# A change to a kernel

A Trainium2 kernel in Tile for eight cores. Each change is traced through the code before it is run; then its result is given, and at the end why.

## The inputs

From the reference program:

~~~python
kernel_name = 'mk_seq_postln_d2_jaxref_r8_9d0209'
~~~

The reference program's inputs, by name, type and shape, before any split over the cores:

~~~text
L0_attn_input: bfloat16 [8, 512, 128]
L0_attn_qkv: bfloat16 [128, 3, 16, 64]
L0_attn_q_bias: bfloat16 [16, 64]
L0_attn_positional: bfloat16 [32, 16, 64]
L0_attn_out_kernel: bfloat16 [1024, 128]
L0_attn_out_bias: bfloat16 [128]
L0_ffn_Wg: bfloat16 [128, 8]
L0_ffn_bg: bfloat16 [8]
L0_ffn_W1: bfloat16 [8, 128, 256]
L0_ffn_b1: bfloat16 [8, 256]
L0_ffn_W2: bfloat16 [8, 256, 128]
L0_ffn_b2: bfloat16 [8, 128]
L1_attn_wq: bfloat16 [128, 128]
L1_attn_bq: bfloat16 [128]
L1_attn_wk: bfloat16 [128, 128]
L1_attn_bk: bfloat16 [128]
L1_attn_wv: bfloat16 [128, 128]
L1_attn_bv: bfloat16 [128]
L1_attn_wo: bfloat16 [128, 128]
L1_attn_bo: bfloat16 [128]
L1_attn_wfq: bfloat16 [128, 128]
L1_attn_bfq: bfloat16 [128]
L1_attn_wfg: bfloat16 [128, 128]
L1_attn_bfg: bfloat16 [128]
L1_attn_up: bfloat16 [16, 1, 8]
L1_attn_uz: bfloat16 [16, 1, 8]
L1_ffn_gate_w: bfloat16 [128, 8]
L1_ffn_w1: bfloat16 [8, 128, 512]
L1_ffn_w2: bfloat16 [8, 512, 128]
~~~

## The kernel

This version passes the check below. Parts that the changes do not touch are left out, as marked.

~~~python
import ml_dtypes
import numpy as np
from concourse import bass, mybir
F32 = mybir.dt.float32
BF = mybir.dt.bfloat16
AF = mybir.ActivationFunctionType
ALU = mybir.AluOpType
AX = mybir.AxisListType
S_W = (3.0 * 128 * 16 * 64) ** (-0.25)
S_O = S_W * (1024 * 128) ** (-0.25)
EPS = 1e-5
CORES = ("core_a", "core_b", "hbm")
def input_shard_spec():
    return {"L0_attn_input": (CORES, None, None)}
def _const_tables():
    s, f = 512, 16
    i = np.arange(f, dtype=np.float64)
    w = 1250.0 ** (-(2 * i) / 32.0)
    t = np.arange(s, dtype=np.float64)
    ang = w[:, None] * t[None, :]
    sn, cs = np.sin(ang), np.cos(ang)
    amp = np.sqrt(2.0) * 32.0 ** (-0.5) / S_W
# ... lines 23 to 53 left out
def kernel(tc, ins, outs, stage=None):
    nc = tc.nc
    out = outs[0]
    V, A, G, T, SP = nc.vector, nc.scalar, nc.gpsimd, nc.tensor, nc.sync
    MAN = {mybir.EngineType.PE, mybir.EngineType.Activation, mybir.EngineType.DVE}
# ... lines 59 to 66 left out
    zero_d = nc.inline_tensor(np.zeros((128, 512), ml_dtypes.bfloat16), name="zeros")
    lt_d = nc.inline_tensor(np.array([[-1.0 if r < c else 0.0 for r in range(8)] for c in range(8)], np.float32), name="lt")
    cst = tc.sbuf_pool(name="cst", bufs=1)
    with cst as C, tc.sbuf_pool(name="wk", bufs=2) as W, tc.psum_pool(name="ps", bufs=2) as PS:
        made = {}
        def ct(shape, dt, name):
            if name not in made:
                made[name] = C.tile(shape, dt, name=name, tag=name)
            return made[name]
        def misc(shape, dt=F32):
            return PS.tile(shape, dt, name="m", tag="m", bufs=4)
# ... lines 78 to 99 left out
        def kt_fill(p0, p1, eng):
            for two in range(2):
                lo = 64 * (1 - two)
                eng.dma_start(out=kk4[lo:lo + 64, p0:p1, two, :], in_=kt_d[:, :].unsqueeze(1).to_broadcast([64, p1 - p0, 512]))
# ... lines 104 to 156 left out
        def late_loads(after):
            for dst in (kkz[0:1, 0, 0:1], f1[0:1, 0, 0:1], f2[0:1, 0, 0, 0:1]):
                G.tensor_copy(dst, after)
            SP.dma_start(out=kkz[:], in_=zero_d[:, :].unsqueeze(1).to_broadcast([128, 16, 512]))
            SP.dma_start(out=f1[:], in_=ins["L1_ffn_w1"][:, :, :].rearrange("e d f -> d e f"))
            SP.dma_start(out=f2[:], in_=ins["L1_ffn_w2"][:, :, :].rearrange("e (f u) d -> f e u d", u=4))
        def tb(name, rows=128):
            o, n = off[name]
            return tabs[0:rows, o:o + n]
# ... lines 166 to 189 left out
        def wq_transposes(hf):
            ps = misc([128, 4, 128], BF)
            for p in range(4):
                T.transpose(ps[:, p, :], wq[:, (4 * hf + p) * 128:(4 * hf + p + 1) * 128], ident)
            V.tensor_copy(wqT[:, 4 * hf:4 * hf + 4, :], ps[:])
        def wq_copies(hf):
            for two, a in ((0, 0), (1, 3)):
                d, x = wqr[:, 4 * hf:4 * hf + 4, a, :], wq3[:, 4 * hf:4 * hf + 4, two, :]
                if hf:
                    G.tensor_copy(d, x)
                else:
                    A.activation(d, x, AF.Copy)
        def wq_fold(p0, p1):
            ps = misc([128, p1 - p0, 128])
            for p in range(p0, p1):
                T.matmul(ps[:, p - p0, :], lhsT=wqT[:, p, :], rhs=ppbd[:, p, :], start=True, stop=True)
            V.tensor_copy(wqr[:, p0:p1, 1:3, :].rearrange("x p a h -> x p (a h)"), ps[:])
        def start():
            wm = misc([128, 128])
            def warm0(n):
                for _ in range(n):
                    T.matmul(wm[:], lhsT=onesb[:, 0:128], rhs=onesb[:, 0:128], start=True, stop=True)
# ... lines 212 to 230 left out
        def start_bias():
            ps = misc([128, 8])
            for p in range(8):
                T.matmul(ps[64:128, p:p + 1], lhsT=ppbd[:, p, 0:64], rhs=vcb[:, p:p + 1], start=True, stop=True)
                T.matmul(ps[0:64, p:p + 1], lhsT=ppbd[:, p, 64:128], rhs=vcb[:, p:p + 1], start=True, stop=True)
            V.tensor_scalar(bqr[64:128, :, 0], ps[64:128, :], 1.0 / S_W, None, ALU.mult)
            V.tensor_scalar(bqr[0:64, :, 1], ps[0:64, :], 1.0 / S_W, None, ALU.mult)
            V.tensor_scalar(bqr[0:64, :, 0], vcb[0:64, :], 1.0 / S_W, None, ALU.mult)
            V.tensor_scalar(bqr[64:128, :, 1], vcb[64:128, :], 1.0 / S_W, None, ALU.mult)
# ... lines 240 to 243 left out
        def vproj(half, j):
            ps = misc([128, 512])
            T.matmul(ps[:], lhsT=xT[:, j * 128:(j + 1) * 128], rhs=wv[:, half * 512:(half + 1) * 512], start=True, stop=True)
            A.activation(vx[j][:, half * 8:half * 8 + 8, 0:64], ps[:].rearrange("t (n h) -> t n h", h=64), AF.Copy)
        def qproj(n, h, mid=None):
            p, two, c = n // 2, n % 2, slice(256 * h, 256 * h + 256)
            ps = misc([128, 256])
            T.matmul(ps[:], lhsT=wqr[:, p, 2 * two:2 * two + 2, :].rearrange("x a h -> x (a h)"), rhs=xT[:, c], start=True, stop=True)
            if mid:
                mid()
            V.scalar_tensor_tensor(qr[:, n, c], ps[:], bqr[:, p, two:two + 1], tqs[two][:, c], ALU.add, ALU.mult)
        def kproj(p):
# ... lines 256 to 262 left out
            ks = W.tile([128, 512], BF, name="ks", tag="ks", bufs=2)
            A.activation(ks[:, lo:512], ps[:], AF.Copy)
            G.tensor_copy(kk[64:128, 2 * p + 1, :], ks[64:128, :])
            lo = 256 if p == 0 else 0
            V.tensor_copy(kk[0:64, 2 * p, lo:512], ks[0:64, lo:512])
        def score(dst, n, j, q0, q1):
            T.matmul(dst, lhsT=kk[:, n, j * 128:(j + 1) * 128], rhs=qr[:, n, q0:q1], start=True, stop=True)
        def causal(ap_list, pattern):
            G.affine_select(ap_list, ap_list, pattern=pattern, compare_op=ALU.is_ge, fill=0.0, base=0, channel_multiplier=-1)
        SC = S_W / 8.0
        units = [(0, n) for n in range(16)] + [(2, n) for n in range(16)] + [(3, n) for n in range(16)]
        def s0(u, P0):
            i, n = u
            s = P0.tile([128, 512], F32, name="S0", tag="S0", bufs=2)
            if i == 0:
                score(s[:, 0:256], n, 0, 0, 256)
                score(s[:, 256:384], n, 1, 128, 256)
            else:
                for j in range(i + 1):
                    score(s[:, j * 128:(j + 1) * 128], n, j, i * 128, (i + 1) * 128)
            return s
        def exp0(u, s):
            i, n = u
            w = 512 if i == 3 else 384
            pt = W.tile([128, 512], BF, name=("pta", "", "ptb", "ptc")[i], tag="pt", bufs=6)
            A.activation(pt[:, 0:w], s[:, 0:w], AF.Exp, scale=SC)
            if i == 0:
                causal(pt[:, 0:384].rearrange("k (c b) -> k c b", b=128)[:, 0:3:2, :], [[0, 2], [1, 128]])
            else:
                causal(pt[:, i * 128:(i + 1) * 128], [[1, 128]])
            return pt
        def pv0(u, pt, st, P0):
            i, n = u
            if i == 0:
                if n % 2 == 0:
                    st["o"] = P0.tile([128, 2, 2, 65], F32, name="o0", tag="o0", bufs=2)
# ... lines 299 to 306 left out
            else:
                if n % 4 == 0:
                    st["o"] = P0.tile([128, 4, 65], F32, name="o0", tag="o0", bufs=2)
# ... lines 310 to 312 left out
                if n % 4 == 3:
                    V.reciprocal(rl[:, i, n - 3:n + 1], o[:, :, 64])
                    V.tensor_tensor(osb[:, i, n - 3:n + 1, :], o[:, :, 0:64],
                                    rl[:, i, n - 3:n + 1].unsqueeze(2).to_broadcast([128, 4, 64]), ALU.mult)
        bg = []
        def advance():
            for g in list(bg):
                if next(g, "end") == "end":
                    bg.remove(g)
        def unsafe(rs, shape):
            b0 = ct(shape, F32, "x2o_2")
            b1_ = ct(shape, F32, "x2o_3")
            bad = ct([128, 1], F32, "uns2")
            badb = ct([128, 1], BF, "uns3")
            V.tensor_scalar(b0[:], rs, 1e-25, None, ALU.is_lt)
            V.scalar_tensor_tensor(b1_[:], rs, 1e20, b0[:], ALU.is_gt, ALU.add, accum_out=bad[:])
            V.tensor_copy(badb[:], bad[:])
            return badb
        def rows(s, scale, vs, d, dst):
            mx = W.tile([128, 1], F32, name="mx", tag="mx", bufs=2)
            V.tensor_reduce(mx[:], s, AX.X, ALU.max)
            V.tensor_scalar(mx[:], mx[:], -scale, None, ALU.mult)
            pr = W.tile([128, 512], BF, name="pr", tag="pt", bufs=6)
# ... lines 336 to 339 left out
            pt = W.tile([128, 4, 128], BF, name="prT", tag="pt", bufs=6)
# ... lines 341 to 344 left out
            lr = W.tile([128, 1], F32, name="lr", tag="lr", bufs=2)
            V.reciprocal(lr[:], o[:, d:d + 1])
            V.tensor_scalar(dst, o[:, 0:d], lr[:], None, ALU.mult)
        K = {}
# ... lines 349 to 384 left out
            G.memset(bvo[:], 0.0)
            one1 = onesb[0:1, 0:1]
            ps = misc([1, 2, 128])
            T.matmul(ps[:, 0, :], lhsT=vb[:, 0:1], rhs=w1s["wfq"][:], start=True, stop=False)
            T.matmul(ps[:, 0, :], lhsT=vb[:, 0:1], rhs=w1s["wfg"][:], start=False, stop=False)
            T.matmul(ps[:, 0, :], lhsT=one1, rhs=r1["bfq"][:], start=False, stop=False)
            T.matmul(ps[:, 0, :], lhsT=one1, rhs=r1["bfg"][:], start=False, stop=True)
            T.matmul(ps[:, 1, :], lhsT=vb[:, 2:3], rhs=w1s["wo"][:], start=True, stop=False)
            T.matmul(ps[:, 1, :], lhsT=one1, rhs=r1["bo"][:], start=False, stop=True)
            V.tensor_copy(bc_row[:], ps[:, 0, :])
            V.tensor_copy(bvo[0:1, :], ps[:, 1, :])
            yield
            upz = ct([128, 2, 16], BF, "upz")
            up1 = ct([128, 2, 16], BF, "up1")
            for k in range(2):
                G.tensor_scalar(upz[:, k, :], tb("m16"), vcol[:, 11 + k:12 + k], -2.0, ALU.mult, ALU.mult)
                G.tensor_scalar(up1[:, k, :], tb("m16"), vcol[:, 11 + k:12 + k], None, ALU.mult)
            yield
            bqk = ct([128, 8], F32, "bqk")
            ps = misc([128, 8])
            for k in range(2):
                for a in range(4):
                    T.matmul(ps[:, 4 * k + a:4 * k + a + 1], lhsT=bpad[:, k, a, :, :].rearrange("o g r -> o (g r)"), rhs=one1, start=True, stop=True)
            V.tensor_scalar(bqk[:, 0:4], ps[:, 0:4], 8.0 ** -0.5, None, ALU.mult)
            V.tensor_copy(bqk[:, 4:8], ps[:, 4:8])
            yield
            G.tensor_scalar(wqp[:, :, :, 0:8], w1s["wq"][:].rearrange("x (a g d) -> x a g d", a=4, g=4), 8.0 ** -0.5, None, ALU.mult)
            G.tensor_copy(wkp[:, :, :, 0:8], w1s["wk"][:].rearrange("x (a g d) -> x a g d", a=4, g=4))
            kcb = ct([128, 4, 512], BF, "kcb")
            K.update(kcb=kcb, bgB=bgB, wqp=wqp, wkp=wkp, cf=cf, xb=xb, b1T=b1T, wc=wc, wgl=wgl,
                     bc_row=bc_row, bvo=bvo, upz=upz, up1=up1, bqk=bqk)
            for _ in range(6):
                yield
            for a in range(4):
                V.tensor_scalar(kcb[:, a, :], tb("kc"), bqk[:, 4 + a:5 + a], None, ALU.add)
                yield
        def stats(pre, mv):
            st = W.tile([128, 6], F32, name="st", tag="st", bufs=4)
            V.bn_stats(st[:], pre)
            V.bn_aggr(mv, st[:])
        def rstd(rs, var):
            A.activation(rs, var, AF.Ln, bias=epsc[:])
            A.activation(rs, rs, AF.Exp, scale=-0.5)
        x1 = ct([128, 4, 128], F32, "x1")
        x2 = ct([128, 4, 128], F32, "x2")
        x2b = ct([128, 4, 128], BF, "x2b")
        x3 = ct([128, 4, 128], F32, "x3")
        x2T = ct([128, 512], BF, "x2T")
        xs = ct([128, 3], F32, "xs")
        kk1 = ct([128, 4, 512], BF, "kk1")
        x2q = x2T[:].rearrange("x (p i) -> x i p", i=4)
        def to_rows(i):
            SP.dma_start(out=x3[32 * i:32 * i + 32, :, :], in_=x2[:, i, :])
        def post0(tl, act, pad=True):
            nt, N, c0, tag = len(tl), 128 * len(tl), 128 * tl[0], f"_{tl[0]}"
            mv = ct([128, nt, 2], F32, "mv" + tag)
            rs = ct([128, nt], F32, "rs" + tag)
            for k, i in enumerate(tl):
                ot = W.tile([128, 8, 128], BF, name="ot", tag="ot", bufs=2)
                ps = misc([128, 8, 128], BF)
                for c in range(8):
                    T.transpose(ps[:, c, :], osb[:, i, 2 * c:2 * c + 2, :].rearrange("t n h -> t (n h)"), ident)
                yield
                if act(k):
                    A.activation(ot[:], ps[:], AF.Copy)
                else:
                    V.tensor_copy(ot[:], ps[:])
                yield
                ps = misc([128, 128])
                for c in range(8):
                    T.matmul(ps[:], lhsT=ot[:, c, :], rhs=wo0[:, c, :], start=c == 0, stop=c == 7)
                yield
                V.scalar_tensor_tensor(x1[:, i, :], ps[:], S_O, K["xb"][:, i, :], ALU.mult, ALU.add)
                stats(x1[:, i, :], mv[:, k, :])
            yield
            rstd(rs[:], mv[:, :, 1])
            yield
            for k, i in enumerate(tl):
                V.tensor_scalar(x1[:, i, :], x1[:, i, :], mv[:, k, 0:1], rs[:, k:k + 1], ALU.subtract, ALU.mult)
            yield
            xt16 = ct([128, N], BF, "xt16" + tag)
            xtl = ct([128, N], BF, "xtl" + tag)
            ps = misc([128, N])
            for k, i in enumerate(tl):
                T.transpose(ps[:, k * 128:(k + 1) * 128], x1[:, i, :], id32[:])
            yield
            A.activation(xt16[:], ps[:], AF.Copy)
            V.tensor_tensor(xtl[:], ps[:], xt16[:], ALU.subtract)
            yield
            def up(e0):
                hh = W.tile([128, 2, 2, N], BF, name="h", tag=f"hm{nt}", bufs=3)
                if nt == 2:
                    for e in (e0, e0 + 1):
                        ph = misc([128, 2, N])
                        for u in range(2):
                            T.matmul(ph[:, u, :], lhsT=w1[:, e, bass.ds(u, 128, step=2)], rhs=xt16[:], start=True, stop=True)
                        for u in range(2):
                            if act(e):
                                A.activation(hh[:, e - e0, u, :], ph[:, u, :], AF.Relu, bias=K["b1T"][:, u, e:e + 1])
                            else:
                                V.tensor_scalar(hh[:, e - e0, u, :], ph[:, u, :], K["b1T"][:, u, e:e + 1], 0.0, ALU.add, ALU.max)
                else:
                    ph = misc([128, 2, 2, N])
                    for e in (e0, e0 + 1):
                        for u in range(2):
                            T.matmul(ph[:, e - e0, u, :], lhsT=b1[:, bass.ds(u, 128, step=2)], rhs=sel[:, e, 0:N], start=True, stop=False)
                            T.matmul(ph[:, e - e0, u, :], lhsT=w1[:, e, bass.ds(u, 128, step=2)], rhs=xt16[:], start=False, stop=True)
                    if act(e0 // 2):
                        A.activation(hh[:], ph[:], AF.Relu)
                    else:
                        V.tensor_scalar(hh[:], ph[:], 0.0, None, ALU.max)
                return hh
            lg = misc([128, nt, 8])
            for k in range(nt):
                T.matmul(lg[:, k, :], lhsT=xt16[:, k * 128:(k + 1) * 128], rhs=wgb[:], start=True, stop=False)
                T.matmul(lg[:, k, :], lhsT=xtl[:, k * 128:(k + 1) * 128], rhs=wgb[:], start=False, stop=True)
            hs = {0: up(0)}
            lt = ct([128, nt, 8], F32, "lt" + tag)
            V.tensor_tensor(lt[:], lg[:], K["bgB"][:].unsqueeze(1).to_broadcast([128, nt, 8]), ALU.add)
            m8 = ct([128, nt, 8], F32, "m8" + tag)
            for k in range(nt):
                V.max(m8[:, k, :], lt[:, k, :])
            ee = ct([128, nt, 8], F32, "ee" + tag)
            V.tensor_tensor(ee[:], lt[:], m8[:, :, 0:1].to_broadcast([128, nt, 8]), ALU.subtract)
            yield
            A.activation(ee[:], ee[:], AF.Exp)
            hs[2] = up(2)
            yield
            cu = ct([128, nt, 8], F32, "cu" + tag)
            den = ct([128, nt], F32, "den" + tag)
            for k in range(nt):
                V.scalar_tensor_tensor(cu[:, k, :], lt[:, k, :], m8[:, k, 1:2], ee[:, k, :], ALU.is_ge, ALU.mult, accum_out=den[:, k:k + 1])
            V.reciprocal(den[:], den[:])
            V.tensor_tensor(cu[:], cu[:], den[:].unsqueeze(2).to_broadcast([128, nt, 8]), ALU.mult)
            def combine(e0, y):
                for e in (e0, e0 + 1):
                    for k, i in enumerate(tl):
                        if nt == 1 and e % 2 == 1:
                            if e == 1:
                                V.tensor_scalar(x2o[:], y[:, k, e - e0, :], cu[:, k, e:e + 1], None, ALU.mult)
                            else:
                                V.scalar_tensor_tensor(x2o[:], y[:, k, e - e0, :], cu[:, k, e:e + 1], x2o[:], ALU.mult, ALU.add)
                        else:
                            V.scalar_tensor_tensor(x2[:, i, :], y[:, k, e - e0, :], cu[:, k, e:e + 1],
                                                   (x1 if e == 0 else x2)[:, i, :], ALU.mult, ALU.add)
                if nt == 1 and e0 == 6:
                    V.tensor_tensor(x2[:, tl[0], :], x2[:, tl[0], :], x2o[:], ALU.add)
            x2o = ct([128, 128], F32, "x2o" + tag) if nt == 1 else None
            y = None
            if nt == 1:
                hs[4] = up(4)
                yield
            for e0 in range(0, 8, 2):
                y0, y = y, misc([128, nt, 2, 128])
                for e in (e0, e0 + 1):
                    for k in range(nt):
                        T.matmul(y[:, k, e - e0, :], lhsT=sel[:, e, :], rhs=b2[:], start=True, stop=False)
                        for u in range(2):
                            T.matmul(y[:, k, e - e0, :], lhsT=hs[e0][:, e - e0, u, k * 128:(k + 1) * 128], rhs=w2[:, e, u, :],
                                     start=False, stop=u == 1)
                if nt == 1 and e0 == 0:
                    hs[6] = up(6)
                if e0 > 0:
                    combine(e0 - 2, y0)
                if tl[0] == 3 and e0 == 4:
                    pc = c_early()
                if tl[0] == 3 and e0 == 6:
                    warm(WM[0])
                yield
                if e0 + 4 < 8 and nt == 2:
                    hs[e0 + 4] = up(e0 + 4)
                    yield
            combine(6, y)
            for k, i in enumerate(tl):
                stats(x2[:, i, :], mv[:, k, :])
            yield
            rstd(rs[:], mv[:, :, 1])
            yield
            for k, i in enumerate(tl):
                V.tensor_scalar(x2b[:, i, :], x2[:, i, :], mv[:, k, 0:1], rs[:, k:k + 1], ALU.subtract, ALU.mult)
            yield
            ps = misc([128, N], BF)
            for k, i in enumerate(tl):
                T.transpose(ps[:, k * 128:(k + 1) * 128], x2b[:, i, :], ident)
            yield
            g = {0: 0, 2: 1, 3: 2}[tl[0]]
            A.activation(x2T[:, c0:c0 + N], ps[:], AF.Copy, accum_out=xs[:, g:g + 1])
            for k, i in enumerate(tl):
                G.tensor_scalar(x2[:, i, :], x2[:, i, :], mv[:, k, 0:1], rs[:, k:k + 1], ALU.subtract, ALU.mult)
                to_rows(i)
            yield
            if tl[0] == 3:
                c_mean(pc)
                set_up_p(0, 1)
            na = 4 // nt
            for b in range(nt):
                ps = misc([128, na, N])
                for a in range(na):
                    T.matmul(ps[:, a, :], lhsT=K["wkp"][:, na * b + a, :, :].rearrange("x g r -> x (g r)"), rhs=x2T[:, c0:c0 + N], start=True, stop=True)
                V.tensor_tensor(kk1[:, na * b:na * b + na, c0:c0 + N], ps[:], K["kcb"][:, na * b:na * b + na, c0:c0 + N], ALU.add)
                if tl[0] != 3:
                    yield
            for gr in range(4):
                r = slice(32 * gr, 32 * gr + 32)
                SP.dma_start(out=kkz[:].rearrange("x (a g) k -> x a g k", g=4)[r, :, gr, c0:c0 + N], in_=kk1[r, :, c0:c0 + N])
            if tl[0] == 3:
                set_up_a(0, 1)
                pq0 = set_up_q(0)
                set_up_p(1, 4)
                warm(WM[1])
                set_up_b(0, 1)
            for j in tl:
                ps = misc([128, 128])
                T.matmul(ps[:], lhsT=x2T[:, j * 128:(j + 1) * 128], rhs=w1s["wv"][:], start=True, stop=True)
                if act(1):
                    A.activation(v1[j][:, :, 0:8], ps[:].rearrange("t (n d) -> t n d", d=8), AF.Copy)
                else:
                    V.tensor_copy(v1[j][:, :, 0:8], ps[:].rearrange("t (n d) -> t n d", d=8))
                if tl[0] != 3:
                    yield
            if tl[0] == 3:
                warm(WM[2])
                set_up_c(0)
                set_up_d(0, pq0)
# ... lines 609 to 616 left out
        def c_early():
            ps = misc([128, 1])
            T.matmul(ps[:], lhsT=K["bc_row"][:], rhs=ones32[:, 0:1], start=True, stop=False)
            for g in range(2):
                T.matmul(ps[:], lhsT=K["wgl"][:], rhs=xs[:, g:g + 1], start=False, stop=False)
            return ps
        def c_mean(ps):
            T.matmul(ps[:], lhsT=K["wgl"][:], rhs=xs[:, 2:3], start=False, stop=True)
            V.tensor_copy(ccol[:], ps[:])
        def set_up_p(i0, i1):
            c = slice(i0 * 128, i1 * 128)
            ps = misc([128, (i1 - i0) * 128])
            T.matmul(ps[:].rearrange("k (i p) -> k i p", p=128), lhsT=K["wc"][:], rhs=x2q[:, i0:i1, :], start=True, stop=True)
            V.tensor_scalar(th[:, c], ps[:], ccol[:], 15.0, ALU.add, ALU.min)
        def set_up_a(i0, i1):
            c = slice(i0 * 128, i1 * 128)
            A.activation(th[:, c], th[:, c], AF.Exp, scale=2.0)
            A.activation(th[:, c], th[:, c], AF.Ln, bias=1.0)
            A.activation(thb[:, c], th[:, c], AF.Exp, scale=-1.0)
        def set_up_b(i0, i1):
            ps = misc([128, i1 - i0, 32])
            for i in range(i0, i1):
                T.matmul(ps[:, i - i0, :], lhsT=thb[:, i * 128:(i + 1) * 128], rhs=K["upz"][:].rearrange("k a n -> k (a n)"), start=True, stop=False)
                T.matmul(ps[:, i - i0, :], lhsT=onesb[:, 0:128], rhs=K["up1"][:].rearrange("k a n -> k (a n)"), start=False, stop=True)
            t = slice(i0, i1)
            A.activation(wz[:, t, :], ps[:], AF.Exp, scale=-1.0)
            A.activation(wz[:, t, :], wz[:, t, :], AF.Ln, bias=1.0)
            A.activation(g3[:, t, 0, :], wz[:, t, 16:32], AF.Exp, scale=2.0)
            A.activation(sg[:, t, :], wz[:, t, 0:16], AF.Exp, scale=-1.0)
            V.scalar_tensor_tensor(g3[:, t, 1, :], sg[:, t, :], -0.5, g3[:, t, 0, :], ALU.add, ALU.mult)
            V.scalar_tensor_tensor(g3[:, t, 2, :], sg[:, t, :], -0.5, g3[:, t, 1, :], ALU.add, ALU.mult)
        def set_up_c(i):
            ci = K["cf"][:, i, :, :, :].rearrange("t a g r -> t r (a g)")
            V.tensor_copy(ci[:, 8:11, :], g3[:, i, :, :])
            V.tensor_tensor(ci[:, 11:14, :], g3[:, i, :, :], ci[:, 8:11, :], ALU.subtract)
            V.tensor_copy(ci[:, 14, :], g3[:, i, 0, :])
        def set_up_q(i):
            ps = misc([128, 4, 128])
            T.matmul(ps[:], lhsT=sel[0:1, 1, :], rhs=sel[0:1, 0:4, :], start=True, stop=False)
            for a in range(4):
                T.matmul(ps[:, a, :], lhsT=K["wqp"][:, a, :, :].rearrange("x g r -> x (g r)"), rhs=x2q[:, i, :], start=False, stop=False)
            return ps
        def set_up_d(i, ps=None):
            for a in range(4):
                if ps is None and a == 0:
                    pq = misc([128, 4, 128])
                if ps is None:
                    T.matmul(pq[:, a, :], lhsT=K["wqp"][:, a, :, :].rearrange("x g r -> x (g r)"), rhs=x2q[:, i, :], start=True, stop=False)
                T.matmul((ps or pq)[:, a, :], lhsT=K["cf"][:, i, a, :, :].rearrange("t g r -> t (g r)"), rhs=ident, start=False, stop=ps is None or a == 3)
            ps = ps or pq
            for a0, a1 in ((0, 1), (1, 4)) if i == 0 else ((0, 4),):
                V.tensor_tensor(qqa[:, i, a0:a1, :], ps[:, a0:a1, :], K["bqk"][:, a0:a1].unsqueeze(2).to_broadcast([128, a1 - a0, 128]), ALU.add)
        WM = (20, 8, 14)
        warmer = []
        def warm(n):
            for r in range(n):
                T.matmul(warmer[0][:, r % 4, :], lhsT=ident, rhs=tb("kc")[:, 0:128], start=True, stop=True)
        def set_up_rest():
            set_up_a(1, 4)
            yield from [None] * 4
            set_up_b(1, 4)
            yield from [None] * 4
            for i in (1, 2, 3):
                set_up_c(i)
                yield
                set_up_d(i)
                yield
        with tc.psum_pool(name="p0", bufs=2) as P0:
            start()
            qproj(0, 0, start_bias)
            kproj(0)
            s = s0(units[0], P0)
            qproj(1, 0)
            wq_fold(1, 4)
            vproj(0, 0)
            qproj(2, 0)
            kproj(1)
            vproj(0, 1)
            vjobs = {4: (1, 0), 5: (1, 1), 9: (0, 2), 10: (0, 3), 11: (1, 2), 13: (1, 3)}
            st = {}
            pts = {}
            def step(t):
                nonlocal s
                if t < 48:
                    pts[t] = exp0(units[t], s)
                if t + 1 < 48:
                    s = s0(units[t + 1], P0)
                if t + 3 < 16:
                    qproj(t + 3, 0)
                if 0 <= t - 11 < 16:
                    qproj(t - 11, 1)
                if t >= 2:
                    pv0(units[t - 2], pts.pop(t - 2), st, P0)
                if t % 2 == 0 and t // 2 + 2 < 8:
                    kproj(t // 2 + 2)
                if t in vjobs:
                    vproj(*vjobs[t])
                if t == 1:
                    wq_transposes(1)
                    wq_copies(1)
                if t == 2:
                    wq_fold(4, 8)
                if t == 6:
                    bg.append(prep())
                if t == 13:
                    late_loads(qr[0:1, 14, 0:1])
                if t == 18:
                    bg.append(post0((0, 1), lambda e: e in (0, 1, 3, 4, 6)))
                if t == 34:
                    bg.append(post0((2,), lambda e: True))
                advance()
            with tc.manual_schedule(engines={mybir.EngineType.PE}):
                for t in range(16):
                    step(t)
            for t in range(16, 50):
                step(t)
        cxs = ct([128, 4, 16, 8], BF, "cxs")
        yt16 = ct([128, 4, 128], BF, "yt16")
        ytl = ct([128, 4, 128], BF, "ytl")
        msk = ct([128, 4, 8], BF, "msk")
        ysb = ct([128, 4, 128], F32, "ysb")
        def s1(t, P1):
            i, n = t // 16, t % 16
            s = P1.tile([128, 4, 128], F32, name="S1", tag="S1", bufs=3)
            for j in range(4):
                T.matmul(s[:, j, :], lhsT=kkz[:, n, j * 128:(j + 1) * 128], rhs=qq[i][:, n // 4, :], start=True, stop=True)
            return s
        def exp1(s):
            pt = W.tile([128, 4, 128], BF, name="pt1", tag="pt", bufs=6)
            A.activation(pt[:], s[:], AF.Exp)
            return pt
        def pv1(t, pt, o):
            n = t % 16
            for j in range(4):
                T.matmul(o[:, n, :], lhsT=pt[:, j, :], rhs=v1[j][:, n, :], start=j == 0, stop=j == 3)
        def evac1(i, o):
            V.reciprocal(rl1[:, i, :], o[:, :, 8])
            V.tensor_tensor(cxs[:, i, :, :], o[:, :, 0:8], rl1[:, i, :].unsqueeze(2).to_broadcast([128, 16, 8]), ALU.mult)
        def chain1(i, o, gap=1):
            evac1(i, o)
            yield from [None] * gap
            ps = misc([128, 128], BF)
            T.transpose(ps[:], cxs[:, i, :, :].rearrange("t n d -> t (n d)"), ident)
            cxT = W.tile([128, 128], BF, name="cxT", tag="cxT", bufs=2)
            V.tensor_copy(cxT[:], ps[:])
            yield from [None] * gap
            ps = misc([128, 128])
            T.matmul(ps[:], lhsT=cxT[:], rhs=w1s["wo"][:], start=True, stop=False)
            T.matmul(ps[:], lhsT=onesb[:, 0:128], rhs=K["bvo"][:], start=False, stop=True)
            V.tensor_tensor(x3[:, i, :], ps[:], x3[:, i, :], ALU.add)
            mv = W.tile([128, 1, 2], F32, name="mv", tag="mv", bufs=2)
            rs = W.tile([128, 1], F32, name="rs", tag="rs", bufs=2)
            stats(x3[:, i, :], mv[:, 0, :])
            yield
            rstd(rs[:], mv[:, :, 1])
            yield
            V.tensor_scalar(x3[:, i, :], x3[:, i, :], mv[:, 0, 0:1], rs[:, 0:1], ALU.subtract, ALU.mult)
            yield from [None] * gap
            ps = misc([128, 128])
            T.transpose(ps[:], x3[:, i, :], id32[:])
            V.tensor_copy(yt16[:, i, :], ps[:])
            V.tensor_tensor(ytl[:, i, :], ps[:], yt16[:, i, :], ALU.subtract)
            vr[i] = mv, rs
            yield from [None] * gap
            lg = misc([128, 8])
            T.matmul(lg[:], lhsT=yt16[:, i, :], rhs=gwb[:], start=True, stop=False)
            T.matmul(lg[:], lhsT=ytl[:, i, :], rhs=gwb[:], start=False, stop=True)
            m8 = W.tile([128, 8], F32, name="n8", tag="n8", bufs=2)
            V.max(m8[:], lg[:])
            ee = W.tile([128, 8], F32, name="e1", tag="e1", bufs=2)
            V.tensor_scalar(msk[:, i, :], lg[:], m8[:, 0:1], None, ALU.is_ge)
            V.tensor_scalar(ee[:], lg[:], m8[:, 0:1], None, ALU.subtract)
            A.activation(ee[:], ee[:], AF.Exp, accum_out=pw[:, i:i + 1])
        vr = {}
        def ffn_parts(i):
            mp = ct([128, 4, 8], F32, "mp4")
            hs, ys = {}, {}
            def up(e, P1=None):
                ph = P1.tile([128, 4, 128], F32, name="S1", tag="S1", bufs=3) if P1 else misc([128, 4, 128])
                for u in range(4):
                    T.matmul(ph[:, u, :], lhsT=f1[:, e, bass.ds(u, 128, step=4)], rhs=yt16[:, i, :], start=True, stop=True)
                hs[e] = h = W.tile([128, 4, 128], BF, name="h1", tag="h1", bufs=4)
                if e in RELU1[i]:
                    A.activation(h[:], ph[:], AF.Relu)
                else:
                    V.tensor_scalar(h[:], ph[:], 0.0, None, ALU.max)
            def down(e, fill=0):
                ys[e] = y = misc([128, 128])
                for _ in range(fill):
                    T.matmul(y[:], lhsT=ident, rhs=tri, start=True, stop=True)
                for u in range(4):
                    T.matmul(y[:], lhsT=hs[e][:, u, :], rhs=f2[:, e, u, :], start=u == 0, stop=u == 3)
            def combine(e):
                V.scalar_tensor_tensor(ysb[:, i, :], ys[e][:], mp[:, i, e:e + 1], (x3 if e == 0 else ysb)[:, i, :], ALU.mult, ALU.add)
            def gates():
                V.reciprocal(pw[:, i:i + 1], pw[:, i:i + 1])
                V.tensor_scalar(mp[:, i, :], msk[:, i, :], pw[:, i:i + 1], None, ALU.mult)
            def norm_b():
                mv, rs = vr[i]
                V.tensor_scalar(mvb[:, i, 0:1], mv[:, 0, 1:2], rs[:], rs[:], ALU.mult, ALU.mult)
                rstd(r0[:, i:i + 1], mvb[:, i, 0:1])
                G.tensor_scalar(oB[:, i, :], x3[:, i, :], r0[:, i:i + 1], None, ALU.mult)
            def norm_a():
                st = W.tile([128, 6], F32, name="st", tag="st", bufs=4)
                V.bn_stats(st[:], ysb[:, i, :])
                V.bn_aggr(mvb[:, i, 1:3], st[:])
                rr = W.tile([128, 1], F32, name="rr", tag="rr", bufs=2)
                rstd(rr[:], mvb[:, i, 2:3])
                if i == 3:
                    V.tensor_scalar(oA[:, i, :], ysb[:, i, :], mvb[:, i, 1:2], keep[:, 3:4], ALU.subtract, ALU.mult)
                    final(2)
                    V.scalar_tensor_tensor(ob[:, 3, :], oA[:, 3, :], rr[:], oB[:, 3, :], ALU.mult, ALU.add)
                else:
                    G.tensor_scalar(oA[:, i, :], ysb[:, i, :], mvb[:, i, 1:2], rr[:], ALU.subtract, ALU.mult)
                    G.tensor_tensor(oA[:, i, :], oA[:, i, :], oB[:, i, :], ALU.subtract)
            return up, down, combine, gates, norm_b, norm_a
        def ffn1(i, parts):
            up, down, combine, gates, norm_b, norm_a = parts
            for e in range(8):
                up(e)
                if e >= 3:
                    combine(e - 3)
                yield
                if e >= 2:
                    down(e - 2)
                if e == 2:
                    gates()
                if e == 3:
                    norm_b()
                yield
            down(6)
            combine(5)
            yield
            down(7)
            combine(6)
            yield
            combine(7)
            norm_a()
        def positions():
            ps = misc([128, 4, 8])
            T.matmul(ps[:].rearrange("t i e -> t (i e)"), lhsT=cap[:].to_broadcast([1, 128]), rhs=ones32[:, 0:32], start=True, stop=False)
            for i in range(4):
                for j in range(4):
                    T.matmul(ps[:, i, :], lhsT=tri if j <= i else tris, rhs=msk[:, j, :], start=False, stop=False)
            return ps
        def counts(badb, slot, dst):
            ps = misc([1, 9])
            for i in range(4):
                T.matmul(ps[:, 0:8], lhsT=onesb[:, 0:1], rhs=msk[:, i, :], start=i == 0, stop=i == 3)
            T.matmul(ps[:, 8:9], lhsT=badb[:], rhs=onesb[:, 0:1], start=True, stop=True)
            V.tensor_copy(cnt[:], ps[:])
            inc = cc.remote_dma_broadcast_einops(dst[:], cnt[:], remote_sem=cc.sems[slot], repeat="R p f -> S p R f")
            cc.wait_inc(cc.sems[slot], inc, acquire=[dst[:]])
        def keeps(src, ps):
            om = ct([1, 8, 8], F32, "om")
            thr = ct([1, 8], F32, "thr")
            V.tensor_tensor(om[:], src[:, :, 0:8], ltr[:].unsqueeze(2).to_broadcast([1, 8, 8]), ALU.mult)
            V.tensor_reduce(thr[:], om[:].rearrange("p r e -> p e r"), AX.X, ALU.add)
            T.matmul(ps[:], lhsT=ones32[:], rhs=thr[:].unsqueeze(1).to_broadcast([1, 4, 8]), start=False, stop=True)
            pq = ct([128, 4, 8], F32, "pq")
            V.tensor_tensor(pq[:], ps[:], msk[:], ALU.mult)
            V.tensor_reduce(keep[:], pq[:], AX.X, ALU.add)
            V.tensor_scalar(keep[:], keep[:], 0.0, None, ALU.is_gt)
        def final(i):
            V.scalar_tensor_tensor(ob[:, i, :], oA[:, i, :], keep[:, i:i + 1], oB[:, i, :], ALU.mult, ALU.add)
        def bcast(slot, dst, i0, i1):
            return cc.remote_dma_broadcast_einops(dst, ob[:, i0:i1, :].rearrange("p i d -> p (i d)"), remote_sem=cc.sems[slot], repeat="R p f -> S p R f")
        def outs_(slot, inc, dst, i0, i1):
            cc.wait_inc(cc.sems[slot], inc, acquire=[dst])
            SP.dma_start(out=out[:, :, :].rearrange("r (p i) d -> p r i d", i=4)[:, :, i0:i1, :],
                         in_=dst.rearrange("p r (i d) -> p r i d", d=128))
        mvb = ct([128, 4, 3], F32, "mvb")
        r0 = ct([128, 4], F32, "r0")
        pw = ct([128, 4], F32, "pw")
        oA = ct([128, 4, 128], F32, "oA")
        oB = ct([128, 4, 128], F32, "oB")
        cap = ct([1, 1], F32, "cap")
        G.memset(cap[:], 160.5)
        keep = ct([128, 4], F32, "keep")
        cnt = ct([1, 9], F32, "cnt")
        allc = ct([1, 8, 9], F32, "allc")
        allc2 = ct([1, 8, 9], F32, "allc2")
        flag = ct([1, 1], mybir.dt.int32, "flag")
        ob = ct([128, 4, 128], BF, "ob")
        oall = [ct([128, 8, 256], BF, "oallA"), ct([128, 8, 256], BF, "oallB"), kk[:, 0:8, :]]
        groups = [list(range(8))]
        RELU1 = ((1, 3, 5), (1, 3, 5), (1, 2, 3, 4, 5, 6, 7), (0, 1, 2, 3, 4, 5, 6, 7))
        bg.append(post0((3,), lambda e: True))
        with tc.psum_pool(name="p1", bufs=2) as P1:
            with tc.manual_schedule(engines=MAN):
                dm = P1.tile([128, 4, 128], F32, name="o1", tag="o1", bufs=1)
                warmer.append(dm)
                rounds = 0
                while bg:
                    if rounds < 2 and len(bg) > 1:
                        next(bg[0])
                    else:
                        advance()
                    rounds += 1
            def with_max():
                neg = wq[:, 0:896]
                for h in range(0, 128, 16):
                    SP.dma_start(out=neg[h:h + 16, :], in_=neg_d[h:h + 16, :])
                with tc.For_i(0, 16, 1) as n:
                    with tc.For_i(0, 4, 1) as i:
                        s = misc([128, 512])
                        q = qr[:, bass.ds(n, 1), bass.ds(i * 128, 128)].rearrange("p o k -> p (o k)")
                        T.matmul(s[:], lhsT=q, rhs=kk[:, bass.ds(n, 1), :].rearrange("p o k -> p (o k)"), start=True, stop=False)
                        T.matmul(s[:], lhsT=ident, rhs=neg[:, bass.ds(384 - i * 128, 512)], start=False, stop=True)
                        rows(s[:], SC, lambda j: vx[j][:, bass.ds(n, 1), :].rearrange("p o k -> p (o k)"), 64,
                             osb[:, bass.ds(i, 1), bass.ds(n, 1), :].rearrange("p i o k -> p (i o k)"))
                with tc.For_i(0, 4, 1) as i:
                    def at(t):
                        return t[:, bass.ds(i, 1), :].rearrange("p o k -> p (o k)")
                    ot = W.tile([128, 8, 128], BF, name="ot", tag="ot", bufs=2)
                    ps = misc([128, 8, 128], BF)
                    for c in range(8):
                        T.transpose(ps[:, c, :], osb[:, bass.ds(i, 1), 2 * c:2 * c + 2, :].rearrange("t o n h -> t (o n h)"), ident)
                    A.activation(ot[:], ps[:], AF.Copy)
                    ps = misc([128, 128])
                    for c in range(8):
                        T.matmul(ps[:], lhsT=ot[:, c, :], rhs=wo0[:, c, :], start=c == 0, stop=c == 7)
                    xa = ct([128, 128], F32, "x2o_3")
                    mv = ct([128, 2], F32, "s_mv")
                    rs = ct([128, 1], F32, "s_rs")
                    V.scalar_tensor_tensor(xa[:], ps[:], S_O, at(K["xb"]), ALU.mult, ALU.add)
                    def norm(dst, src):
                        stats(src, mv[:])
                        rstd(rs[:], mv[:, 1:2])
                        G.tensor_scalar(dst, src, mv[:, 0:1], rs[:], ALU.subtract, ALU.mult)
                    norm(xa[:], xa[:])
                    xh = ct([128, 128], BF, "xt16_3")
                    xl = ct([128, 128], BF, "xtl_3")
                    ps = misc([128, 128])
                    T.transpose(ps[:], xa[:], id32[:])
                    V.tensor_copy(xh[:], ps[:])
                    V.tensor_tensor(xl[:], ps[:], xh[:], ALU.subtract)
                    lg = misc([128, 8])
                    T.matmul(lg[:], lhsT=xh[:], rhs=wgb[:], start=True, stop=False)
                    T.matmul(lg[:], lhsT=xl[:], rhs=wgb[:], start=False, stop=True)
                    lt = ct([128, 8], F32, "s_lt")
                    m8 = ct([128, 8], F32, "s_m8")
                    ee = ct([128, 8], F32, "s_ee")
                    cu = ct([128, 8], F32, "s_cu")
                    den = ct([128, 1], F32, "s_den")
                    V.tensor_tensor(lt[:], lg[:], K["bgB"][:], ALU.add)
                    V.max(m8[:], lt[:])
                    V.tensor_scalar(ee[:], lt[:], m8[:, 0:1], None, ALU.subtract)
                    A.activation(ee[:], ee[:], AF.Exp)
                    V.scalar_tensor_tensor(cu[:], lt[:], m8[:, 1:2], ee[:], ALU.is_ge, ALU.mult, accum_out=den[:])
                    V.reciprocal(den[:], den[:])
                    G.tensor_scalar(cu[:], cu[:], den[:], None, ALU.mult)
                    with tc.For_i(0, 8, 1) as e:
                        se = sel[:, bass.ds(e, 1), :].rearrange("p o c -> p (o c)")
                        ph = misc([128, 2, 128])
                        for u in range(2):
                            T.matmul(ph[:, u, :], lhsT=b1[:, bass.ds(u, 128, step=2)], rhs=se, start=True, stop=False)
                            T.matmul(ph[:, u, :], lhsT=w1[:, bass.ds(e, 1), bass.ds(u, 128, step=2)].rearrange("p o c -> p (o c)"), rhs=xh[:], start=False, stop=True)
                        h = W.tile([128, 2, 128], BF, name="hs", tag="pt", bufs=6)
                        A.activation(h[:], ph[:], AF.Relu)
                        y = misc([128, 128])
                        T.matmul(y[:], lhsT=se, rhs=b2[:], start=True, stop=False)
                        for u in range(2):
                            T.matmul(y[:], lhsT=h[:, u, :], rhs=w2[:, bass.ds(e, 1), u, :].rearrange("p o c -> p (o c)"), start=False, stop=u == 1)
                        V.scalar_tensor_tensor(xa[:], y[:], cu[:, bass.ds(e, 1)], xa[:], ALU.mult, ALU.add)
                    norm(at(x2), xa[:])
                    G.tensor_copy(at(x2b), at(x2))
                    ps = misc([128, 128], BF)
                    T.transpose(ps[:], at(x2b), ident)
                    cols = bass.ds(i * 128, 128)
                    V.tensor_copy(x2T[:, cols], ps[:])
                    ps = misc([128, 4, 128])
                    for a in range(4):
                        T.matmul(ps[:, a, :], lhsT=K["wkp"][:, a, :, :].rearrange("x g r -> x (g r)"), rhs=x2T[:, cols], start=True, stop=True)
                    V.tensor_tensor(kk1[:, :, cols], ps[:], K["kcb"][:, :, cols], ALU.add)
                    for gr in range(4):
                        r = slice(32 * gr, 32 * gr + 32)
                        SP.dma_start(out=kkz[:].rearrange("x (a g) k -> x a g k", g=4)[r, :, gr, cols], in_=kk1[r, :, cols])
                    ps = misc([128, 128])
                    T.matmul(ps[:], lhsT=x2T[:, cols], rhs=w1s["wv"][:], start=True, stop=True)
                    V.tensor_copy(v1a[:, bass.ds(i, 1), :, 0:8].rearrange("t o n d -> t (o n) d"), ps[:].rearrange("t (n d) -> t n d", d=8))
                for i in range(4):
                    to_rows(i)
                G.memset(xs[:, 1:3], 0.0)
                V.tensor_reduce(xs[:, 0:1], x2T[:], AX.X, ALU.add)
                c_mean(c_early())
                set_up_p(0, 4)
                set_up_a(0, 4)
# ... lines 1005 to 1036 left out
                with tc.For_i(0, 4, 1) as i:
                    def at(t):
                        return t[:, bass.ds(i, 1), :].rearrange("p o k -> p (o k)")
                    def col(t):
                        return t[:, bass.ds(i, 1)]
                    ps = misc([128, 128], BF)
                    T.transpose(ps[:], cxs[:, bass.ds(i, 1), :, :].rearrange("t o n d -> t (o n d)"), ident)
                    cxT = W.tile([128, 128], BF, name="cxT", tag="cxT", bufs=2)
# ... lines 1045 to 1082 left out
                    with tc.For_i(0, 8, 1) as e:
# ... lines 1084 to 1086 left out
                        h = W.tile([128, 4, 128], BF, name="hs1", tag="pt", bufs=6)
# ... lines 1088 to 1096 left out
            def both(i, o):
                yield from chain1(i, o, 2)
                yield from ffn1(i, parts[i])
            parts = [ffn_parts(i) for i in range(4)]
            bg.append(set_up_rest())
            with tc.manual_schedule(engines={mybir.EngineType.PE}):
                ss = {0: s1(0, P1), 1: s1(1, P1)}
                pts = {}
                o = None
                for t in range(66):
# ... lines 1107 to 1111 left out
                    if t >= 2 and n == 0:
                        o = P1.tile([128, 16, 9], F32, name="o1", tag="o1", bufs=1)
                    for tt in () if t < 2 or n < 3 else range(t - 5, t - 1) if n == 3 else (t - 2,):
                        pv1(tt, pts.pop(tt), o)
                    if t >= 2 and n == 15 and t < 65:
                        bg.append(both(t // 16 - 1, o))
                    if t < 64:
                        advance()
            al = {mybir.EngineType.PE, mybir.EngineType.Activation, mybir.EngineType.DVE}
            with tc.manual_schedule(engines=al):
                assert len(bg) == 1, bg
                bg.clear()
                last = chain1(3, o)
                up, down, combine, gates, norm_b, norm_a = parts[2]
                next(last)
                gates()
                up(3, P1)
                down(0)
                up(4, P1)
                combine(0)
                next(last)
                down(1)
                up(5, P1)
                combine(1)
                next(last)
                down(2)
                next(last)
                up(6, P1)
                down(3)
# ... lines 1141 to 1144 left out
                down(4, 6)
                next(last)
                combine(3)
                next(last)
                down(5)
                combine(4)
                next(last, None)
            with tc.collective(replica_groups=groups, shared_outs=[allc[:], allc2[:], oall[0][:], oall[1][:], oall[2]], sems=5) as cc:
                with tc.manual_schedule(engines=al):
# ... lines 1154 to 1209 left out
~~~

## The check

Each version is built for the chip and then run in the instruction-level simulator with its race detector on. The run must end, and the outputs must be finite and agree with the reference within bounds. A version can fail by a data race, a semaphore race, a deadlock, NaN or inf, wrong values, a read of memory that it has not written, or a refusal by the build. The simulator fills memory that was never written with NaN and refuses most reads of bytes that still belong to an earlier tile. Tile gives a tile its slot at its first write; tiles of one tag take their slots in the order in which the code first writes them, while other ready work may be reordered; a deadlock over slots is found when the kernel is built.

## Change 1, to the kernel above

~~~diff
--- before.py
+++ after.py
@@ -472,7 +472,7 @@
             V.tensor_tensor(xtl[:], ps[:], xt16[:], ALU.subtract)
             yield
             def up(e0):
-                hh = W.tile([128, 2, 2, N], BF, name="h", tag=f"hm{nt}", bufs=3)
+                hh = W.tile([128, 2, 2, N], BF, name="h", tag="h1" if tl[0] == 3 else f"hm{nt}", bufs=4 if tl[0] == 3 else 3)
                 if nt == 2:
                     for e in (e0, e0 + 1):
                         ph = misc([128, 2, N])
@@ -722,7 +722,7 @@
                     late_loads(qr[0:1, 14, 0:1])
                 if t == 18:
                     bg.append(post0((0, 1), lambda e: e in (0, 1, 3, 4, 6)))
-                if t == 34:
+                if t == 46:
                     bg.append(post0((2,), lambda e: True))
                 advance()
             with tc.manual_schedule(engines={mybir.EngineType.PE}):
@@ -908,10 +908,9 @@
                 warmer.append(dm)
                 rounds = 0
                 while bg:
-                    if rounds < 2 and len(bg) > 1:
-                        next(bg[0])
-                    else:
-                        advance()
+                    advance()
+                    if rounds < 9:
+                        warm(6)
                     rounds += 1
             def with_max():
                 neg = wq[:, 0:896]
~~~

### Trace

1. The hunks, in order.
   - Hunk 1: in `up(e0)`, `hh` for `tl[0] == 3` moves from W tag `hm1` (3 slots) to tag `h1` (4 slots). The other generators keep `hm1` or `hm2`.
   - Hunk 2: `post0((2,))` is appended at t = 46 instead of t = 34. It touches `osb[:, 2]`, `x2`, `xs[:, 1:2]`, `kk1`, `kkz`, `v1` and PSUM tag `m`.
   - Hunk 3: the drain loop drops its two rounds that advance only `bg[0]`. It now calls `advance()` every round, and for rounds 0 to 8 adds `warm(6)`, which writes `dm` (tag `o1`).

2. Hunk 1, shapes. For N = 128, `hh` is [128,2,2,128] BF, 1024 bytes per partition. The other user of the tag, `h = W.tile([128, 4, 128], BF, name="h1", tag="h1", bufs=4)`, is also 1024 bytes with 4 slots. `post0((3,))` makes four tiles: up(0), up(2), up(4), up(6). The last readers are the `y` matmuls of e0 = 6, all in code before any `ffn_parts` `up(e)`. Four tiles in four slots need no wait, and the later users wait on matmuls already issued. Closed.

3. Hunk 3, the warm matmuls. `warmer.append(dm)` precedes the loop, and `warm` reads `ident` and `tb("kc")`, which are already used earlier. Each writes a 128-column piece of one [128,4,128] F32 tile, 2048 bytes, one bank. Nothing reads `dm`, and all its writers are TensorE. The Trainium skill's PSUM page says matmuls complete in program order, so the writes do not race. Closed.

4. Hunk 2, is the input ready? Units (2, n) are indices 16 to 31, and `pv0` runs them at t = 18 to 33. `osb[:, 2]` is whole before t = 46.

5. Segments of an nt = 1 generator, one per `next`:
   - 1 transposes; 2 `ot`; 3 `wo0`; 4 `x1`; 5 `rstd`; 6 normalise; 7 transpose; 8 `xt16`.
   - 9 `lg` and up(0); 10 up(2); 11 up(4).
   - 12 e0=0 and up(6); 13 e0=2; 14 e0=4; 15 e0=6.
   - 16 combine(6); 17 `rstd`; 18 `x2b`; 19 transposes; 20 `x2T` with `accum_out=xs[:, g:g + 1]`; 21 `kk1`; 22 `v1`.

6. Lead of `post0((2,))` over `post0((3,))`. In the old code it ran at t = 34 to 49, 16 segments, plus two solo rounds, 18 ahead. In the new code t = 46, 47, 48, 49 give 4 segments, and the loop then advances both each round. In round r (from 1), (2) runs segment r + 4, then (3) runs segment r.

7. PSUM tag `m`, 4 slots. Does the tighter overlap exhaust it?
   - r = 1: (2) segment 5 holds none, (3) holds one.
   - r = 8: (2) segment 12 peaks at two, (3) holds none.
   - r = 14: (2) segment 18 holds none, (3) ends with Y4 and `pc`.
   - r = 15: (2) segment 19 takes one, giving three, and (3) takes Y6, giving four. `combine(4 - 2...)`, here `combine(e0 - 2, y0)` with e0 = 6, then frees Y4.

   Four fit. No slot cycle appears in these lines.

8. Cross-generator data: does (3) read anything that (2) makes? Segment 14 of (3) contains `if tl[0] == 3 and e0 == 4: pc = c_early()`. `c_early` issues `T.matmul(ps[:], lhsT=K["wgl"][:], rhs=xs[:, g:g + 1], ...)` for g = 0 and 1. Column 1 comes from `g = {0: 0, 2: 1, 3: 2}[tl[0]]` in segment 20 of (2).
   - Old lead of 18: when (3) ran segment 14, segment 20 of (2) was long past.
   - New lead of 4: in round 14, (2) is at segment 18, `x2b`. Segment 20 comes in round 16.

   The read of `xs[:, 1:2]` is therefore issued two rounds before its only printed writer on this path.

9. Can scheduling mend this? Tile derives dependencies from trace order. The read has no earlier writer of column 1, and the later accumulator write becomes a write-after-read that waits for the matmul. `manual_schedule(engines=MAN)` also covers PE and Activation, so their order stays as written.

10. Is column 1 written earlier elsewhere? `xs = ct([128, 3], F32, "xs")` only makes the tile. Column 0 is written by `post0((0, 1))`, by count around t = 41. `G.memset(xs[:, 1:3], 0.0)` sits in `with_max`, whose definition comes after the loop. The omitted lines show no writer and none is assumed. The bytes are thus unwritten when the matmul reads them, and `c_mean` would carry them into `ccol` and `th`.

11. Remaining places. `c_mean` reads `xs[:, 2:3]`, written in segment 20 of the same generator, so that is ordered. `set_up_p(1, 4)` in (3)'s segment 21 reads `x2q` columns of all tiles; (2) wrote its part in round 16, before round 21. `kkz` and `v1` of tile 2 come in rounds 17 and 18, before `s1`. These close.

12. Forecast: the one fault found is certain on every schedule. `c_early` consumes `xs[:, 1:2]` before it is ever written, memory that the simulator fills with NaN. The failure should be met as an unwritten read; a NaN report downstream is the nearest alternative.

Verdict before the run: it reads memory that it has not written, or goes out of bounds (chance of passing: 4 in 100).

### Result

The version read memory that it had not written, or went out of bounds.

~~~text
concourse.bass_interp.WorkerFailure: Worker process crashed during simulation: 1 (exit code 1), 2 (exit code 1), 3 (exit code 1), 4 (exit code 1), 5 (exit code 1), 6 (exit code 1), 7 (exit code 1), 8 (exit code 1)
Worker 1 raised RuntimeError: Attempt to read data for sbuf tensor xs_226 (id: 65) accessed memory that's uninitialized
(The other workers' errors are in this exception's `raised`, and on stderr.)
~~~

## Trying a fix

Steps 8 and 10 found this: the tensor `xs_226` (id: 65) of worker 1's message is `xs`, whose column 1 `c_early` reads too soon after hunks 2 and 3. The read must follow segment 20 of tile 2; `c_mean` does, and the change's timing stays.

~~~diff
--- before.py
+++ after.py
@@ -618,9 +618,9 @@
             ps = misc([128, 1])
             T.matmul(ps[:], lhsT=K["bc_row"][:], rhs=ones32[:, 0:1], start=True, stop=False)
-            for g in range(2):
-                T.matmul(ps[:], lhsT=K["wgl"][:], rhs=xs[:, g:g + 1], start=False, stop=False)
+            T.matmul(ps[:], lhsT=K["wgl"][:], rhs=xs[:, 0:1], start=False, stop=False)
             return ps
         def c_mean(ps):
-            T.matmul(ps[:], lhsT=K["wgl"][:], rhs=xs[:, 2:3], start=False, stop=True)
+            for g in (1, 2):
+                T.matmul(ps[:], lhsT=K["wgl"][:], rhs=xs[:, g:g + 1], start=False, stop=g == 2)
             V.tensor_copy(ccol[:], ps[:])
         def set_up_p(i0, i1):
~~~

Column 1 is now read in round 21, after its write in round 16; column 0 stays early. The same three terms enter one accumulation group, and `with_max` calls both helpers after its memset. No tile is added: tag `m` still peaks at four of four slots in round 15, with the transpose of tile 2, Y4, Y6 and `pc`. That tight count and the left-out lines are the remaining risk. Chance of passing: 88 in 100.

The patched version passed the check.

The run confirms that the printed check passes with column 1 read in `c_mean`; the patched version was not run on a chip. The patch cures the fault and keeps every hunk of the change. It gives up only the early issue of one matmul, which moves from segment 14 to segment 21. Calling `c_early()` directly before `c_mean(pc)` would also put the read after its writer, with more work issued late; that version was not run.

## Why change 1 failed

The order in which the code is traced decides: a write traced later gives an earlier read no wait. In the passing kernel, t = 34 gave 16 segments and the two solo rounds two more, so tile 2 led by 18 and its sum was traced first. That rests on the code's order and the message. A chip would be harmed too (not run): the mean in `ccol` would take whatever bytes the column held in place of tile 2's sum.

The trace in hindsight. The forecast before the first run was right. Step 8 decided it, with a lead of 4. Three slips did not matter. Step 7 quotes "`combine(4 - 2...)`"; the code has `combine(e0 - 2, y0)`, which at e0 = 6 is `combine(4, y0)`. Its line for r = 8 says "(3) holds none", but tile 3's transpose tile from segment 7 is read only in its segment 8, traced after tile 2's segment 12, so three slots are held there; four still suffice. Step 11 says "`kkz` and `v1` of tile 2 come in rounds 17 and 18"; the `kkz` DMA stands after segment 21's yield, so both belong to segment 22, round 18, and only `kk1` to round 17. The message names `xs` but no column; together with the pass of the patch, which moves only the read of column 1, it settles step 10's doubt whether a left-out line had written column 1 earlier. The pass of the patched version agrees with step 7's count of four slots in round 15, which the patch leaves as it was.

To carry over. When a change moves the start of one of several interleaved generators, count the segments between each cross-generator write and its read with the new lead. A read traced before its writer gets no wait.
